# A change to a kernel

A Trainium2 kernel in raw Bass. Each change is traced through the code before it is run; then its result is given, and at the end why.

## The inputs

The reference program's inputs, by name, type and shape:

~~~text
L0_attn_x: float32 [4, 512, 128]
L0_attn_qkv_w: float32 [384, 128]
L0_attn_proj_w: float32 [128, 128]
L0_attn_proj_b: float32 [128]
L0_attn_slopes: float32 [16]
L0_ffn_w1_w: float32 [512, 128]
L0_ffn_w1_s: float32 [512]
L0_ffn_w2_w: float32 [512, 128]
L0_ffn_w2_s: float32 [512]
L0_ffn_h1_w: float32 [512, 512]
L0_ffn_h1_s: float32 [512]
L0_ffn_h2_w: float32 [512, 512]
L0_ffn_h2_s: float32 [512]
L0_ffn_w3_w: float32 [128, 512]
L0_ffn_w3_s: float32 [128]
L1_attn_ln_w: float32 [128]
L1_attn_ln_b: float32 [128]
L1_attn_proj_W: float32 [128, 128]
L1_attn_proj_b: float32 [128]
L1_attn_fconv_W: float32 [128, 128]
L1_attn_fconv_b: float32 [128]
L1_attn_bconv_W: float32 [128, 128]
L1_attn_bconv_b: float32 [128]
L1_attn_deltaBC_W: float32 [96, 128]
L1_attn_dt_W: float32 [128, 64]
L1_attn_dt_b: float32 [128]
L1_attn_A_log: float32 [128, 16]
L1_attn_D: float32 [128]
L1_ffn_w_router: float32 [8, 128]
L1_ffn_w_gate: float32 [256, 128]
L1_ffn_w_down: float32 [8, 128, 256]
L2_attn_Mq: float32 [128, 512]
L2_attn_Mk: float32 [128, 512]
L2_attn_Mv: float32 [128, 128]
L2_ffn_r1_w: float32 [64, 134]
L2_ffn_r1_b: float32 [64]
L2_ffn_r2_w: float32 [32, 64]
L2_ffn_w_up: float32 [32, 512, 128]
L2_ffn_w_down: float32 [32, 128, 256]
L2_ffn_a_up: float32 [16, 256, 128]
L2_ffn_a_down: float32 [16, 128, 128]
L3_attn_w_q: float32 [128, 128]
L3_attn_w_k: float32 [128, 128]
L3_attn_w_v: float32 [128, 128]
L3_attn_w_o: float32 [128, 128]
L3_ffn_gate_weight: float32 [8, 128]
L3_ffn_W1: float32 [8, 128, 512]
L3_ffn_b1: float32 [8, 512]
L3_ffn_W2: float32 [8, 512, 128]
L3_ffn_b2: float32 [8, 128]
L3_ffn_Ws1: float32 [128, 512]
L3_ffn_bs1: float32 [512]
L3_ffn_Ws2: float32 [512, 128]
L3_ffn_bs2: float32 [128]
~~~

## The kernel

This version passes the check below. Parts that the changes do not touch are left out, as marked.

~~~python
import concourse.bass as bass
from concourse import mybir
from contextlib import ExitStack
import numpy as np
F32 = mybir.dt.float32
BF16 = mybir.dt.bfloat16
I32 = mybir.dt.int32
U32 = mybir.dt.uint32
ALU = mybir.AluOpType
ACT = mybir.ActivationFunctionType
AX = mybir.AxisListType
B = 4
N = 512
T = B * N
C = 128
P = 128
TT = T // P
LN_EPS = 1e-5
START = 1
def cols(i, size=N):
    return bass.ds(i * size, size)
# ... lines 22 to 29 left out
    def sb(self, ctx, name, shape, dt=F32):
        return ctx.enter_context(self.nc.sbuf_tensor(name, shape, dt))
    def ps(self, ctx, name, shape, dt=F32):
        return ctx.enter_context(self.nc.psum_tensor(name, shape, dt))
    def sem(self, name, software_dma=False):
        ctx = self.ctx if self.stage_ctx is None else self.stage_ctx
        handle = ctx.enter_context(self.nc.semaphore(name))
        if not software_dma:
            self.unstarted.append(handle)
        self.stage_sems.append(handle)
        return handle
    def flag(self, name):
        return self.sem(name, software_dma=True)
# ... lines 43 to 59 left out
def layernorm_stage(core, xT, tag, out=None, prefetch=None, wide_range=False):
    out = xT if out is None else out
    nc = core.nc
    centred_ready, square_ready, var_ready, logvar_ready, rstd_ready = core.norm_sems
# ... lines 64 to 125 left out
HEADS = 16
HD = C // HEADS
# ... lines 128 to 135 left out
LEAST_AT = 96
LEAST_ROWS = 3
PAIRS_OF_TILES = QT - 1
LOWER_ROWS = LEAST_ROWS + 9 * PAIRS_OF_TILES
WINDOW = N + (QT - 1) * P
def attention_stage(core, A, xT, tag, alibi, first):
    nc = core.nc
    stacks_dram = nc.dram_tensor(f"{tag}_stacks", (2, B, C, len(Q_PARTS), N), BF16).ap()
    rows = LEAST_AT + (LOWER_ROWS if alibi else LEAST_ROWS)
    with ExitStack() as mem:
        M = {"v": core.sb(mem, f"{tag}_v", [P, TT, C]),
# ... lines 147 to 153 left out
            M["bias"] = core.sb(mem, f"{tag}_bias", [P, HEADS, WINDOW])
            M["steps"] = core.sb(mem, f"{tag}_steps", [P, P], BF16)
# ... lines 156 to 178 left out
    wproj, bproj, bias = M["wproj"], M["bproj"], M.get("bias")
# ... lines 180 to 183 left out
    v_kept = core.sem(f"{tag}_v_kept")
# ... lines 185 to 343 left out
def attend(core, A, xT, tag, stacks_dram, M):
    nc = core.nc
    qs, ks, v_all, vpad, wproj, bproj = M["qs"], M["ks"], M["v"], M["vpad"], M["wproj"], M["bproj"]
    bias = M.get("bias")
# ... lines 348 to 350 left out
    scores_ready = core.sem(f"{tag}_scores")
# ... lines 352 to 358 left out
    probs_ready = core.sem(f"{tag}_probs")
# ... lines 360 to 364 left out
    inverse_ready = core.sem(f"{tag}_inverse")
    LOADS = 2
    TAIL = QT + 2
    with ExitStack() as mem:
# ... lines 369 to 371 left out
        probs = core.sb(mem, f"{tag}_probs_sb", [P, 4, 2, N])
        values = core.sb(mem, f"{tag}_values_sb", [P, GROUPS, N])
        inverse = core.sb(mem, f"{tag}_inv", [P, 2, HEADS])
# ... lines 375 to 383 left out
        def wait(engine, semaphore, value):
            if not isinstance(value, int) or value > 0:
                engine.wait_ge(semaphore, START + value)
# ... lines 387 to 401 left out
            def steps(i, first=False, last=False):
                for g in range(GROUPS):
                    k = GROUPS * i + g
                    sp.wait_ge(least_split, START + k + 1)
                    for r in range(LEAST_ROWS):
                        sp.dma_start(qs[LEAST_AT + r:LEAST_AT + r + 1, g * GROUP:(g + 1) * GROUP, :]
                                     .rearrange("r h (t p) -> r (h t) p", p=P),
                                     least_parts[:, g % 2, r, :]).then_inc(least_placed[g % 2], 16)
                    if not (first if g < 2 else last):
                        sp.wait_ge(turned_ready, START + U * (k - 1))
                        load_stacks(sp, stacks_dram, M, (g + 2) % GROUPS, i if g < 2 else i + 1)
# ... lines 413 to 424 left out
        def _(pe):
# ... lines 426 to 482 left out
            def steps(i):
                for g in range(GROUPS):
                    for n in range(U):
                        if has_scores(i):
                            scores(i, g, n)
                        if has_turned(i, g):
                            turned(*before(i, g, 2), n)
                        if n == 0 and has_turned(i, g, 1):
                            turn_least(*before(i, g, 1))
                        if n in (1, 3) and has_turned(i, g, 3):
                            sum_values(*before(i, g, 3), KT - 1, n // 2)
                        if n % 2 == 1 and n >= 5 and has_turned(i, g):
                            sum_values(*before(i, g, 2), *divmod((n - 5) // 2, 2))
                        if g == 2 and n in (6, 9, 12, 15) and has_turned(i, 0, 1):
                            tail(i - 1, (n - 6) // 3)
                        if g == 3 and n in (3, 8) and has_turned(i, 0, 1):
                            tail(i - 1, QT + n // 8)
            run(pe, steps)
        @block.scalar
        def _(act):
            def exps(i, g, j):
# ... lines 504 to 506 left out
                nc.scalar.activation(probs[:, j % 4, :, :], t_ps[j % 2][:, :, :], ACT.Exp,
                                     scale=-1.0).then_inc(probs_ready, 1)
# ... lines 509 to 514 left out
            def steps(i):
                for g in range(GROUPS):
                    for j in range(U // 2):
                        if has_turned(i, g):
                            exps(*before(i, g, 2), j)
                        if j == 1 and has_turned(i, g, 3):
                            keep_values(*before(i, g, 3))
                        if g == 3 and j == 2 and has_turned(i, 0, 1):
                            act.wait_ge(tail_written, START + TAIL * (i - 1) + QT + 1)
                            nc.scalar.activation(headsT[:, :], tail_ps[:, :], ACT.Copy).then_inc(tail_read, 1)
            run(act, steps)
        @block.vector
        def _(dve):
# ... lines 528 to 564 left out
            def add(i):
                dve.wait_ge(tail_written, START + TAIL * (i + 1))
                nc.vector.scalar_tensor_tensor(out=xT[:, cols(i)], in0=tail_ps[:, :], scalar=bproj[:, 0:1],
                                               in1=xT[:, cols(i)], op0=ALU.add, op1=ALU.add).then_inc(tail_read, 1)
            def steps(i):
                for g in range(GROUPS):
                    for n in range(U):
                        if has_scores(i):
                            least_of(i, g, n)
                        if n < 2 and has_turned(i, g, 1):
                            for step in ((0, 1, 2), (3,))[n]:
                                split_least(*before(i, g, 1), step)
                        if has_turned(i, 0, 1):
                            if g == 2 and n in (8, 11, 14):
                                normalise(i - 1, (n - 8) // 3)
                            if g == 3 and n == 1:
                                normalise(i - 1, QT - 1)
                            if g == 3 and n == 11:
                                add(i - 1)
# ... lines 584 to 586 left out
def gated_mlp_stage(core, A, xT):
# ... lines 588 to 597 left out
    out_ready = core.sem("f0_out")
    added = core.sem("f0_added")
    with ExitStack() as mem:
# ... lines 601 to 617 left out
        def scale(n, m=0):
            return scales[:, n * HT + m:n * HT + m + 1]
# ... lines 620 to 656 left out
        def _(act):
            def silus(i):
                for m in range(HT):
                    act.wait_ge(up_ready, START + HT * i + m + 1)
                    act.wait_ge(gated_ready, START + HT * i + max(m - 1, 0))
                    nc.scalar.activation(silu[:, m % 2, :], up_ps[2 * (m % 2)][:, :], ACT.Silu,
                                         scale=scale(0, m)).then_inc(silu_ready, 1)
            def gelu1(i):
                act.wait_ge(hid2_ready, START + HT * i)
                for m in range(HT):
                    act.wait_ge(hid1_ready, START + HT * i + m + 1)
                    nc.scalar.activation(hid1[:, m, :], hid_ps[m][:, :], ACT.Gelu,
                                         scale=scale(2, m)).then_inc(gelu1_ready, 1)
            def gelu2(i):
                act.wait_ge(out_ready, START + i)
                for m in range(HT):
                    act.wait_ge(hid2_ready, START + HT * i + m + 1)
                    nc.scalar.activation(hid2[:, m, :], hid_ps[m][:, :], ACT.Gelu,
                                         scale=scale(3, m)).then_inc(gelu2_ready, 1)
# ... lines 676 to 684 left out
        def _(dve):
# ... lines 686 to 693 left out
            def add(i):
                dve.wait_ge(out_ready, START + i + 1)
                nc.vector.scalar_tensor_tensor(out=xT[:, cols(i)], in0=hid_ps[0][:, :], scalar=scale(4),
                                               in1=xT[:, cols(i)], op0=ALU.mult, op1=ALU.add).then_inc(added, 1)
# ... lines 698 to 702 left out
BRANCHES = 2
STATES = 16
DT_RANK = 64
# ... lines 706 to 715 stand in the diff
        sb = lambda name, shape, dt=F32: core.sb(mem, f"s_{name}", shape, dt)
        delta = sb("delta", [C, 2, BRANCHES, N])
        du = sb("du", [C, 2, BRANCHES, N])
        ud = sb("ud", [C, 2, N])
        z = sb("z", [C, 2, N])
        bc_parts = sb("bc_parts", [BC_PARTS * BC, 2, BRANCHES, N], BF16)
        decay = sb("decay", [C, STATES])
# ... lines 723 to 727 left out
        wdt = sb("wdt", [BRANCHES * DT_RANK, C])
        minus = sb("minus", [BRANCHES * BC, BRANCHES * BC], BF16)
        cst = sb("cst", [C, 7])
        alog = sb("alog", [C, STATES])
# ... lines 732 to 736 left out
        xp = sb("xp", [C, N])
        v = sb("v", [C, BRANCHES, N])
        e = sb("e", [C, BRANCHES, N])
        u = sb("u", [C, BRANCHES, N])
# ... lines 741 to 748 stand in the diff
        first_loaded = core.flag("s_first_loaded")
        loaded = core.flag("s_loaded")
        select_loaded = core.flag("s_select_loaded")
# ... lines 752 to 756 left out
        square_ready = core.flag("s_square")
        var_ready = core.flag("s_var")
        logvar_ready = core.flag("s_logvar")
        rstd_ready = core.flag("s_rstd")
        xn_ready = core.flag("s_xn_ready")
        xp_ps_ready = core.flag("s_xp_ps")
        xp_ready = core.flag("s_xp_ready")
        v_ps_ready = core.flag("s_v_ps")
# ... lines 765 to 773 left out
        part_ready = core.flag("s_part")
        placed = core.flag("s_placed")
        delta_ready = core.flag("s_delta_ready")
# ... lines 777 to 783 stand in the diff
        c_ready = core.flag("s_c")
        dA_ready = core.flag("s_dA_ready")
        input_ready = core.flag("s_input")
        scanned = core.flag("s_scanned")
        read_out = core.flag("s_read_out")
        summed = core.flag("s_summed")
        y_read = core.flag("s_y_read")
        def load_weights(sp):
            for dst, name in ((cst[:, :], "cst"), (wide[:, :, :], "wide"), (alog[:, :], "alog")):
                sp.dma_start(dst, A[f"s_{name}"]).then_inc(first_loaded, 16)
            for dst, name in ((wdr[:, :], "wdr"), (wbc[:, :], "wbc"), (wdt[:, :], "wdt"), (minus[:, :], "minus")):
                sp.dma_start(dst, A[f"s_{name}"]).then_inc(loaded, 16)
# ... lines 796 to 798 left out
        b_ps = core.ps(mem, "s_b_ps", [C, BRANCHES, N])
# ... lines 800 to 803 left out
        def wait(engine, semaphore, value):
            if value > 0:
                engine.wait_ge(semaphore, value)
        def steps(k):
            if k < len(FIRST_STEPS):
                return [(1, s) for s in FIRST_STEPS[k]]
            return [(j, s) for j in range(1, B) for s in [k - STATES * (j - 1) + EARLY] if 0 <= s < STEPS]
# ... lines 811 to 820 left out
        def _(pe):
            def prepare(j, s):
                if s == 1:
                    wait(pe, part_ready, BC_PARTS * j)
                    wait(pe, square_ready, j + 1)
                    nc.tensor.matmul(prep[:, :], core.avg[:, :], square[:, :], start=True,
                                     stop=True).then_inc(var_ready, 1)
                if s == 3:
                    wait(pe, bias_kept, 2)
                    wait(pe, xn_ready, j + 1)
                    nc.tensor.matmul(prep[:, :], wxp[:, :], xn[:, :], start=True, stop=True).then_inc(xp_ps_ready, 1)
                if s in (4, 5):
                    r = s - 4
                    wait(pe, xp_ready, j + 1)
# ... lines 835 to 862 stand in the diff
            def spread_b(p):
                i, n = divmod(p, STATES)
                wait(pe, placed, 16 * BRANCHES * BC_PARTS * (i + 1))
                wait(pe, b_kept, p)
                for r in range(BRANCHES):
                    last = nc.tensor.matmul(b_ps[:, r, :], select[:, n, :], bc_parts[:, i % 2, r, :],
                                            start=True, stop=True)
                last.then_inc(b_ready, 1)
            def spread_c(p):
                i, n = divmod(p, STATES)
                wait(pe, read_out, p)
                for r in range(BRANCHES):
                    last = nc.tensor.matmul(c_ps[:, r, :], select[:, STATES + n, :], bc_parts[:, i % 2, r, :],
                                            start=True, stop=True)
                last.then_inc(c_ready, 1)
            def add_up(p):
                i, n = divmod(p, STATES)
                if n == 0:
                    wait(pe, y_read, i)
# ... lines 882 to 884 left out
                for r in range(BRANCHES):
                    last = nc.tensor.matmul(y_ps[:, :], core.ident[:, :], hc[:, p % 2, r, :], start=False,
                                            stop=(n == STATES - 1 and r == BRANCHES - 1))
                last.then_inc(summed, 1)
            wait(pe, first_loaded, 48)
            nc.tensor.matmul(prep[:, 0:1], wide[:, 0, :], cst[:, 1:2], start=True, stop=True).then_inc(bias_ready, 1)
            wait(pe, bias_kept, 1)
# ... lines 892 to 905 stand in the diff
        @block.scalar
        def _(act):
            def prepare(j, s):
                if s == 0:
                    wait(act, var_ready, j)
                    nc.scalar.activation(square[:, :], xT[:, cols(j)], ACT.Square).then_inc(square_ready, 1)
                if s == 1:
                    wait(act, var_ready, j + 1)
                    nc.scalar.activation(logvar[:, :], prep[:, :], ACT.Ln,
                                         bias=core.eps[:, 0:1]).then_inc(logvar_ready, 1)
                    wait(act, logvar_ready, j + 1)
                    wait(act, xn_ready, j)
                    nc.scalar.activation(rstd[:, :], logvar[:, :], ACT.Exp, scale=-0.5).then_inc(rstd_ready, 1)
                if s == 3:
                    wait(act, bias_kept, 1)
                    wait(act, z_ready, j)
# ... lines 922 to 929 stand in the diff
                        wait(act, u_ready if n else delta_ready, j + 1 if n else j)
                    nc.scalar.activation(v[:, r, :], prep[:, :], ACT.Relu, bias=bias)
                    nc.scalar.activation(e[:, r, :], prep[:, :], ACT.Abs, bias=bias).then_inc(terms_ready, 1)
                if s in (6, 14):
# ... lines 934 to 956 stand in the diff
                wait(act, scanned, p)
                nc.scalar.activation(dA[:, :, 1:N], delta[:, i % 2, :, 1:N], ACT.Exp,
                                     scale=decay[:, n:n + 1]).then_inc(dA_ready, 1)
            nc.scalar.preload_act_table_set("natural_log_exp_and_others")
            wait(act, first_loaded, 48)
            nc.scalar.activation(decay[:, :], alog[:, :], ACT.Exp).then_inc(exp_a_ready, 1)
            for s in range(STEPS):
                prepare(0, s)
# ... lines 965 to 977 stand in the diff
        def _(pool):
            def prepare(j, s):
# ... lines 980 to 1038 stand in the diff
            nc.vector.tensor_tensor(xp_bias[:, :], prep[:, 0:1], cst[:, 2:3], ALU.add).then_inc(bias_kept, 1)
# ... lines 1040 to 1064 stand in the diff
MOE_HT = MOE_HID // P
CAPACITY = -(-T * 5 // (EXPERTS * 4))
def moe_stage(core, A, xT):
    with ExitStack() as mem:
# ... lines 1069 to 1085 left out
def moe_route(core, xT, wr, tri, ones, iota, loaded, combine):
# ... lines 1087 to 1094 left out
    with ExitStack() as mem:
# ... lines 1096 to 1104 left out
        place = core.sb(mem, "m_place", [P, TT, E])
# ... lines 1106 to 1165 left out
def moe_experts(core, xT, wg, wd, loaded, combine):
# ... lines 1167 to 1176 left out
    added = core.sem("m_added")
    with ExitStack() as mem:
# ... lines 1179 to 1218 left out
        def _(dve):
            with dve.Fori(0, B) as i:
# ... lines 1221 to 1236 left out
                nc.vector.tensor_tensor(xT[:, cols(i)], t_ps[:, :], xT[:, cols(i)], ALU.add).then_inc(added, 1)
QH = 8
QK = 64
VD = C // QH
HTOK = N // QH
Q_UNITS = QH * HTOK // P
Q_PAIRS = Q_UNITS // 2
Q_SLOTS = QH * Q_PAIRS
Q_GROUPS = B * Q_SLOTS
# ... lines 1246 to 1274 stand in the diff
        mask = core.sb(mem, "q_mask", [C, 2])
        centred = core.sb(mem, "q_xc", [C, N])
        square = core.sb(mem, "q_sq", [C, N])
        logvar = core.sb(mem, "q_lv", [C, N])
        rstd = core.sb(mem, "q_rs", [C, N])
        q = core.sb(mem, "q_q", [P, 2, QH, N])
        k = core.sb(mem, "q_k", [P, 2, QH, Q_UNITS, HTOK])
        v = core.sb(mem, "q_v", [P, 2, Q_UNITS, QH, VD])
        vs = core.sb(mem, "q_vs", [P, 2, Q_UNITS, QH, VD])
# ... lines 1284 to 1297 stand in the diff
            r = g % (Q_BANKS // 2)
            return s_ps[:, 2 * r:2 * r + 2, :]
        PROJS = QH
        @block.sync
        def _(sp):
            for dst, name in ((wqk[:, :, :], "wqk"), (wv[:, :, :], "wv"), (mask[:, :], "mask")):
                sp.dma_start(dst, A[f"q_{name}"]).then_inc(loaded, 16)
# ... lines 1305 to 1312 stand in the diff
                if s == 0:
                    wait(pe, v_kept, j)
                    nc.tensor.matmul(p_ps[:, :], core.avg[:, :], xT[:, cols(j)], start=True,
                                     stop=True).then_inc(mean_ready, 1)
                if s == 2:
                    wait(pe, square_ready, j + 1)
                    nc.tensor.matmul(p_ps[:, :], core.avg[:, :], square[:, :], start=True,
                                     stop=True).then_inc(var_ready, 1)
                if 4 <= s < 4 + PROJS:
                    n = s - 4
                    if n == 0:
                        wait(pe, normed_ready, j + 1)
                    if j > 0 or n >= Q_BANKS:
                        wait(pe, proj_kept, PROJS * j + n - (0 if j > 0 else Q_BANKS - 1))
# ... lines 1327 to 1337 left out
            def scores(g):
# ... lines 1339 to 1341 left out
                if s == 0:
                    wait(pe, proj_kept, PROJS * (i + 1))
                    wait(pe, q_copied, 16 * PROJS * (i + 1))
                wait(pe, probs_ready, 2 * (g - Q_BANKS // 2 + 1))
                banks = score_banks(g)
                for e in range(2):
                    rows = slice(e * QK, (e + 1) * QK)
                    last = nc.tensor.matmul(banks[:, e, :], k[rows, i % 2, h, 2 * t:2 * t + 2, :],
                                            q[rows, i % 2, :, tok], start=True, stop=True)
                last.then_inc(scores_ready, 1)
            def outputs(d):
                wait(pe, scaled_ready, d + 1)
                if d % Q_HALF == 0:
# ... lines 1355 to 1363 stand in the diff
            for s in range(Q_SLOTS):
# ... lines 1365 to 1374 stand in the diff
            def prepare(j, s):
                if s == 2:
                    wait(act, var_ready, j + 1)
                    nc.scalar.activation(logvar[:, :], p_ps[:, :], ACT.Ln,
                                         bias=core.eps[:, 0:1]).then_inc(logvar_ready, 1)
                    wait(act, logvar_ready, j + 1)
                    nc.scalar.activation(rstd[:, :], logvar[:, :], ACT.Exp, scale=-0.5).then_inc(rstd_ready, 1)
                if s == 4 + PROJS:
                    wait(act, v_ps_ready, j + 1)
                    nc.scalar.activation(v[:, j % 2, :, :, :],
                                         p_ps[:, :].rearrange("p (h u d) -> p u h d", h=QH, u=Q_UNITS),
                                         ACT.Copy).then_inc(v_kept, 1)
            nc.scalar.preload_act_table_set("natural_log_exp_and_others")
            for s in range(Q_SLOTS):
                prepare(0, s)
            for g in range(Q_GROUPS):
# ... lines 1391 to 1400 stand in the diff
                    prepare(g // Q_SLOTS + 1, g % Q_SLOTS)
        @block.gpsimd
        def _(pool):
            def prepare(j, s):
                if s == 1:
# ... lines 1406 to 1436 stand in the diff
            def prepare(j, s):
                if s == 0:
                    wait(dve, mean_ready, j + 1)
                    nc.vector.tensor_tensor(centred[:, :], xT[:, cols(j)], p_ps[:, :],
                                            ALU.subtract).then_inc(centred_ready, 1)
                if s == 3:
                    wait(dve, rstd_ready, j + 1)
                    nc.vector.tensor_tensor(xT[:, cols(j)], centred[:, :], rstd[:, :],
# ... lines 1445 to 1450 stand in the diff
                nc.vector.scalar_tensor_tensor(out=x, in0=o_ps[:, :, 0, :], scalar=mask[:, 0:1], in1=x,
                                               op0=ALU.mult, op1=ALU.add).then_inc(even_added, 1)
                wait(dve, even_added, n + 1)
                nc.vector.scalar_tensor_tensor(out=x, in0=o_ps[:, :, 1, :], scalar=mask[:, 1:2], in1=x,
                                               op0=ALU.mult, op1=ALU.add).then_inc(added, 1)
            for s in range(Q_SLOTS):
                prepare(0, s)
            wait(dve, loaded, 48)
# ... lines 1459 to 1477 stand in the diff
X_INTER = 256
X_ROUTER = C // 2
PART_ROWS = 32
STAT_ROWS = 3 * PART_ROWS
# ... lines 1482 to 1521 left out
def sparse_stats(core, xT, r1x, r1s, r1b, pick, loaded, xt, hT):
# ... lines 1523 to 1525 left out
    mean_ready = core.sem("x_mean")
    centred_ready = core.sem("x_centred")
# ... lines 1528 to 1536 left out
    with ExitStack() as mem:
# ... lines 1538 to 1544 left out
        b_ps = core.ps(mem, "x_b_ps", [P, T])
# ... lines 1546 to 1611 left out
def sparse_route(core, A, xt, hT, weight, slot, slots_dram, results_dram, dispatched):
    nc = core.nc
    E = X_EXPERTS
    loaded = core.sem("x_r2_loaded")
# ... lines 1616 to 1626 left out
    with ExitStack() as mem:
# ... lines 1628 to 1632 left out
        probs = core.sb(mem, "x_probs", [P, TT, E])
# ... lines 1634 to 1911 left out
def choice_stage(core, A, xT):
    with ExitStack() as mem:
        M = {"gates": core.sb(mem, "c_gates", [GATE_ROWS, T]),
# ... lines 1915 to 1927 left out
        loaded = core.sem("c_loaded")
# ... lines 1929 to 1942 left out
def choice_route(core, xT, M, wr, tri, ones, ones_b, bits, unit, loaded, shared_loaded):
# ... lines 1944 to 1966 left out
    with ExitStack() as mem:
# ... lines 1968 to 1982 left out
        before = core.sb(mem, "c_before", [P, E])
# ... lines 1984 to 2042 left out
        def _(act):
# ... lines 2044 to 2046 left out
            def chunk(i):
                for m in range(CH_HT):
# ... lines 2049 to 2052 left out
                    nc.scalar.activation(hid[:, m, :], up_ps[m % 2][:, :], ACT.Gelu_apprx_tanh,
                                         bias=b1[:, E, m:m + 1]).then_inc(gelu_ready, 1)
# ... lines 2055 to 2142 left out
def choice_experts(core, A, xT, M, w_loaded):
# ... lines 2144 to 2148 left out
    loaded = core.sem("c_b_loaded")
# ... lines 2150 to 2154 left out
    added = core.sem("c_added")
    with ExitStack() as mem:
# ... lines 2157 to 2199 left out
        def _(act):
            with act.Fori(0, B) as i:
                for e in range(E):
                    for m in range(CH_HT):
# ... lines 2204 to 2207 left out
                        nc.scalar.activation(hid[:, e % 2, m, :], up_ps[u % RING][:, :], ACT.Gelu_apprx_tanh,
                                             bias=b1[:, e, m:m + 1]).then_inc(gelu_ready, 1)
# ... lines 2210 to 2222 left out
def rope_tables(angles, order):
# ... lines 2224 to 2226 left out
    scale = np.float32(-(HD ** -0.5))
    one = np.stack([cos * scale, sin * scale, cos, sin], 1).astype(np.float32)
# ... lines 2229 to 2234 left out
    L = {}
# ... lines 2236 to 2263 left out
    L = {}
# ... lines 2265 to 2269 left out
def lay_ssm(I):
    L = {}
# ... lines 2272 to 2276 left out
    L["s_cst"] = np.stack([S[n] for n in ("ln_w", "ln_b", "proj_b", "fconv_b", "bconv_b", "dt_b", "D")], 1)
    L["s_alog"] = S["A_log"]
    L["s_minus"] = -np.eye(BRANCHES * BC).astype(mybir.dt.np(BF16))
    rows = np.arange(3 * BC)[:, None, None] % BC == np.arange(BC)[None, :, None]
    L["s_select"] = np.broadcast_to(rows, (3 * BC, BC, P)).astype(mybir.dt.np(BF16))
    return L
def lay_moe(I):
    L = {}
    L["m_wr"] = I["L1_ffn_w_router"].T
    L["m_iota"] = np.broadcast_to(np.arange(EXPERTS, dtype=np.float32), (P, TT, EXPERTS))
    L["m_wg"] = I["L1_ffn_w_gate"].T
    L["m_wd"] = I["L1_ffn_w_down"].transpose(2, 0, 1).reshape(MOE_HT, P, EXPERTS * C).transpose(1, 0, 2)
# ... lines 2289 to 2296 stand in the diff
def lay_sparse(I):
    L = {}
    S = {k[7:]: a for k, a in I.items() if k.startswith("L2_ffn_")}
    L["x_wu"] = S["w_up"].transpose(2, 0, 1)
    L["x_wd"] = S["w_down"].reshape(X_EXPERTS, C, X_INTER // P, P).transpose(3, 0, 2, 1)
# ... lines 2302 to 2317 left out
    L = {}
# ... lines 2319 to 2326 left out
    L = {}
# ... lines 2328 to 2356 left out
    L = {"x": I["L0_attn_x"].reshape(T, C).T,
         "tri": (np.arange(P)[:, None] <= np.arange(P)[None, :]).astype(np.float32),
         "ones": np.ones((P, P), np.float32)}
# ... lines 2360 to 2362 left out
def network(nc, A, out):
    with ExitStack() as ctx:
        core = Core(nc, ctx)
        xT = core.sb(ctx, "xT", [C, T])
        core.ident = core.sb(ctx, "ident", [P, P])
        core.avg = core.sb(ctx, "avg", [P, P])
        core.eps = core.sb(ctx, "eps", [P, 1])
        core.one = core.sb(ctx, "one", [P, 1])
        core.centre = core.sb(ctx, "centre", [P, P])
        core.ones_row = core.sb(ctx, "ones_row", [P, N])
        loaded = core.sem("x_loaded")
# ... lines 2374 to 2414 left out
~~~

## The check

Each version is built for the chip and then run in the instruction-level simulator with its race detector on. The run must end, and the outputs must be finite and agree with the reference within bounds. A version can fail by a data race, a semaphore race, a deadlock, NaN or inf, wrong values, a read of memory that it has not written, or a refusal by the build. The simulator fills memory that was never written with NaN and refuses most reads of bytes that still belong to an earlier tile. The race detector takes semaphore waits and drains, with what follows from them, as order. Queue order serves between TensorE's matmuls and transposes, except in the row-tile case below; on another engine it does not order a compute instruction's write after an earlier compute instruction's read, whatever the distance. It also counts as data races, when nothing orders them, two engines on one PSUM bank and 32-partition quadrant, reads included; two matmuls from different row tiles of one tiling mode into one bank and quadrant; and two Pool instructions in which different Q7 cores both read or both write the same 16 partitions, the cores being counted from each operand's start partition. A wait on an engine's compute instruction covers its earlier compute instructions. Most reads of SBUF or PSUM bytes last written under another tensor's name are refused, padding included.

## Change 1, to the kernel above

~~~diff
--- before.py
+++ after.py
@@ -706,10 +706,11 @@
 BC = 2 * STATES
 BC_PARTS = 3
 PAIRS = B * STATES
-STEPS = 17
-EARLY = 2
-FIRST_STEPS = ((0, 1), (2, 3))
-LEAD = 3
+STEPS = 18
+EARLY = 4
+FIRST_STEPS = ((0, 1), (2, 3), (4, 5), (6, 7))
+B_RING = 4
+IN_RING = 3
 def ssm_stage(core, A, xT):
     nc = core.nc
     with ExitStack() as mem:
@@ -741,8 +742,10 @@
         rank = sb("rank", [BRANCHES * DT_RANK, N])
         parts = sb("parts", [BRANCHES * BC, BC_PARTS, N], BF16)
         sigmoid = sb("sigmoid", [C, N])
-        bs = sb("bs", [C, LEAD, BRANCHES, N])
-        dbu = sb("dbu", [C, 2, BRANCHES, N])
+        below = sb("below", [C, N])
+        doubled = sb("doubled", [C, 2, N])
+        bs = sb("bs", [C, B_RING, BRANCHES, N])
+        dbu = sb("dbu", [C, IN_RING, BRANCHES, N])
         h = sb("h", [C, 2, BRANCHES, N])
         hc = sb("hc", [C, 2, BRANCHES, N])
         yz = sb("yz", [C, N])
@@ -777,7 +780,12 @@
         du_ready = core.flag("s_du_ready")
         z_ready = core.flag("s_z_ready")
         gate_exp_ready = core.flag("s_gate_exp")
+        gate_abs_ready = core.flag("s_gate_abs")
+        gate_log_ready = core.flag("s_gate_log")
         gate_sum_ready = core.flag("s_gate_sum")
+        below_ready = core.flag("s_below_ready")
+        doubled_ready = core.flag("s_doubled_ready")
+        added_up = core.flag("s_added_up")
         sigmoid_ready = core.flag("s_sigmoid")
         b_ready = core.flag("s_b")
         b_kept = core.flag("s_b_kept")
@@ -835,28 +843,28 @@
                     wait(pe, terms_ready, 4 * j + r)
                     nc.tensor.matmul(prep[:, :], wide[:, 1 + r, :], xp[:, :], start=True,
                                      stop=True).then_inc(v_ps_ready, 1)
-                if s == 8:
+                if s == 9:
                     wait(pe, loaded, 64)
                     wait(pe, u_ready, j + 1)
                     for r in range(BRANCHES):
                         last = nc.tensor.matmul(prep[r * DT_RANK:(r + 1) * DT_RANK, :], wdr[:, :], u[:, r, :],
                                                 start=True, stop=True)
                     last.then_inc(rank_ps_ready, 1)
-                if s in (9, 10):
-                    r = s - 9
+                if s in (10, 11):
+                    r = s - 10
                     rows = slice(r * DT_RANK, (r + 1) * DT_RANK)
                     wait(pe, rank_ready, j + 1)
                     wait(pe, terms_ready, 4 * j + 2 + r)
                     nc.tensor.matmul(prep[:, :], wdt[rows, :], rank[rows, :], start=True,
                                      stop=True).then_inc(v_ps_ready, 1)
-                if s == 11:
+                if s == 12:
                     wait(pe, terms_ready, 4 * j + 4)
                     for r in range(BRANCHES):
                         last = nc.tensor.matmul(prep[r * BC:(r + 1) * BC, :], wbc[:, 0:BC], u[:, r, :], start=True,
                                                 stop=True)
                     last.then_inc(bc_ps_ready, 1)
-                if s in (12, 13):
-                    n = s - 12
+                if s in (13, 14):
+                    n = s - 13
                     wait(pe, part_ready, BC_PARTS * j + n + 1)
                     nc.tensor.matmul(prep[0:BRANCHES * BC, :], minus[:, :], parts[:, n, :], start=False,
                                      stop=True, skip_group_check=True).then_inc(bc_ps_ready, 1)
@@ -892,14 +900,14 @@
             for s in range(STEPS):
                 prepare(0, s)
             wait(pe, select_loaded, 16)
-            for p in range(LEAD):
+            for p in range(B_RING):
                 spread_b(p)
             for k in range(PAIRS):
                 spread_c(k)
                 if k > 0:
                     add_up(k - 1)
-                if k + LEAD < PAIRS:
-                    spread_b(k + LEAD)
+                if k + B_RING < PAIRS:
+                    spread_b(k + B_RING)
                 for j, s in steps(k):
                     prepare(j, s)
             add_up(PAIRS - 1)
@@ -922,8 +930,8 @@
                     wait(act, xp_ps_ready, j + 1)
                     nc.scalar.activation(xp[:, :], prep[:, :], ACT.Identity,
                                          bias=xp_bias[:, 0:1]).then_inc(xp_ready, 1)
-                if s in (4, 5, 9, 10):
-                    n = {4: 0, 5: 1, 9: 2, 10: 3}[s]
+                if s in (4, 5, 10, 11):
+                    n = {4: 0, 5: 1, 10: 2, 11: 3}[s]
                     r, bias = n % 2, cst[:, 3 + n:4 + n] if n < 2 else cst[:, 5:6]
                     wait(act, v_ps_ready, 4 * j + n + 1)
                     if n % 2 == 0:
@@ -934,23 +942,42 @@
                     n = 2 * j + (0 if s == 6 else 1)
                     wait(act, terms_ready, 2 * n + 2)
                     nc.scalar.activation(e[:, :, :], e[:, :, :], ACT.Exp, scale=-1.0).then_inc(exp_ready, 1)
+                if s in (7, 15):
+                    n = 2 * j + (0 if s == 7 else 1)
                     wait(act, exp_ready, n + 1)
                     nc.scalar.activation(e[:, :, :], e[:, :, :], ACT.Ln, bias=core.one[:, 0:1]).then_inc(log_ready, 1)
-                if s == 7:
-                    wait(act, z_ready, j)
-                    nc.scalar.activation(sigmoid[:, :], xp[:, :], ACT.Exp, scale=-1.0).then_inc(gate_exp_ready, 1)
+                if s == 3:
+                    wait(act, sigmoid_ready, j)
+                    wait(act, xp_ready, j + 1)
+                    nc.scalar.activation(sigmoid[:, :], xp[:, :], ACT.Abs).then_inc(gate_abs_ready, 1)
                 if s == 8:
+                    wait(act, gate_abs_ready, j + 1)
+                    nc.scalar.activation(sigmoid[:, :], sigmoid[:, :], ACT.Exp, scale=-1.0).then_inc(gate_exp_ready, 1)
+                if s == 11:
+                    wait(act, gate_exp_ready, j + 1)
+                    nc.scalar.activation(sigmoid[:, :], sigmoid[:, :], ACT.Ln,
+                                         bias=core.one[:, 0:1]).then_inc(gate_log_ready, 1)
+                if s == 12:
+                    wait(act, gate_sum_ready, j)
+                    nc.scalar.activation(below[:, :], xp[:, :], ACT.Relu, scale=-1.0).then_inc(below_ready, 1)
+                if s == 16:
+                    wait(act, gate_sum_ready, j + 1)
+                    nc.scalar.activation(sigmoid[:, :], sigmoid[:, :], ACT.Exp, scale=-1.0).then_inc(sigmoid_ready, 1)
+                if s == 17:
+                    wait(act, added_up, j - 1)
+                    nc.scalar.activation(doubled[:, j % 2, :], xT[:, cols(j)], ACT.Copy, scale=2.0).then_inc(doubled_ready, 1)
+                if s == 9:
                     wait(act, rank_ps_ready, j + 1)
                     nc.scalar.activation(rank[:, :], prep[:, :], ACT.Copy).then_inc(rank_ready, 1)
-                if s in (11, 12, 13):
-                    n = s - 11
+                if s in (12, 13, 14):
+                    n = s - 12
                     wait(act, bc_ps_ready, BC_PARTS * j + n + 1)
                     wait(act, placed, 16 * BRANCHES * (BC_PARTS * (j - 1) + n + 1))
                     nc.scalar.activation(parts[:, n, :], prep[0:BRANCHES * BC, :], ACT.Copy).then_inc(part_ready, 1)
             def keep_b(p):
                 wait(act, b_ready, p + 1)
-                wait(act, input_ready, p - LEAD + 1)
-                nc.scalar.activation(bs[:, p % LEAD, :, :], b_ps[:, :, :], ACT.Copy).then_inc(b_kept, 1)
+                wait(act, input_ready, p - B_RING + 1)
+                nc.scalar.activation(bs[:, p % B_RING, :, :], b_ps[:, :, :], ACT.Copy).then_inc(b_kept, 1)
             def decays(p):
                 i, n = divmod(p, STATES)
                 wait(act, delta_ready, i + 1)
@@ -965,13 +992,13 @@
             wait(act, decay_signed, 1)
             wait(act, firsts_zeroed, 1)
             decays(0)
-            for p in range(LEAD):
+            for p in range(B_RING):
                 keep_b(p)
             for k in range(PAIRS):
                 if k + 1 < PAIRS:
                     decays(k + 1)
-                if k + LEAD < PAIRS:
-                    keep_b(k + LEAD)
+                if k + B_RING < PAIRS:
+                    keep_b(k + B_RING)
                 for j, s in steps(k):
                     prepare(j, s)
         @block.gpsimd
@@ -980,59 +1007,63 @@
                 if s == 2:
                     wait(pool, rstd_ready, j + 1)
                     nc.gpsimd.tensor_tensor(xn[:, :], xT[:, cols(j)], rstd[:, :], ALU.mult).then_inc(xn_ready, 1)
-                if s == 7:
+                if s == 8:
                     wait(pool, log_ready, 2 * j + 1)
                     nc.gpsimd.tensor_tensor(u[:, :, :], v[:, :, :], e[:, :, :], ALU.add).then_inc(u_ready, 1)
-                if s == 8:
+                if s == 9:
                     wait(pool, u_ready, j + 1)
                     nc.gpsimd.tensor_tensor(ud[:, j % 2, :], u[:, 0, :], u[:, 1, :], ALU.add).then_inc(usum_ready, 1)
-                if s == 9:
+                if s == 10:
                     wait(pool, usum_ready, j + 1)
                     nc.gpsimd.tensor_scalar(ud[:, j % 2, :], ud[:, j % 2, :], cst[:, 6:7], None,
                                             ALU.mult).then_inc(ud_ready, 1)
-                if s == 10:
-                    wait(pool, gate_exp_ready, j + 1)
-                    nc.gpsimd.tensor_scalar(sigmoid[:, :], sigmoid[:, :], 1.0, None, ALU.add).then_inc(gate_sum_ready, 1)
-                if s == 12:
+                if s == 13:
+                    wait(pool, below_ready, j + 1)
+                    wait(pool, gate_log_ready, j + 1)
+                    nc.gpsimd.tensor_tensor(sigmoid[:, :], sigmoid[:, :], below[:, :],
+                                            ALU.add).then_inc(gate_sum_ready, 1)
+                if s == 17:
                     wait(pool, sigmoid_ready, j + 1)
                     wait(pool, y_read, j - 1)
                     nc.gpsimd.tensor_tensor(z[:, j % 2, :], xp[:, :], sigmoid[:, :], ALU.mult).then_inc(z_ready, 1)
-                if s == 15:
+                if s == 16:
                     wait(pool, log_ready, 2 * j + 2)
                     nc.gpsimd.tensor_tensor(delta[:, j % 2, :, :], v[:, :, :], e[:, :, :],
                                             ALU.add).then_inc(delta_ready, 1)
-                if s == 16:
+                if s == 17:
                     wait(pool, delta_ready, j + 1)
                     nc.gpsimd.tensor_tensor(du[:, j % 2, :, :], delta[:, j % 2, :, :], u[:, :, :],
                                             ALU.mult).then_inc(du_ready, 1)
+            def add_gated(i):
+                wait(pool, y_read, i + 1)
+                wait(pool, doubled_ready, i + 1)
+                nc.gpsimd.tensor_tensor(xT[:, cols(i)], doubled[:, i % 2, :], yz[:, :], ALU.add).then_inc(added_up, 1)
             def inputs(p):
                 i = p // STATES
                 wait(pool, du_ready, i + 1)
                 wait(pool, b_kept, p + 1)
-                wait(pool, scanned, p - 1)
-                nc.gpsimd.tensor_tensor(dbu[:, p % 2, :, :], du[:, i % 2, :, :], bs[:, p % LEAD, :, :],
+                wait(pool, scanned, p - IN_RING + 1)
+                nc.gpsimd.tensor_tensor(dbu[:, p % IN_RING, :, :], du[:, i % 2, :, :], bs[:, p % B_RING, :, :],
                                         ALU.mult).then_inc(input_ready, 1)
             for s in range(STEPS):
                 prepare(0, s)
             inputs(0)
+            inputs(1)
             for k in range(PAIRS):
-                if k + 1 < PAIRS:
-                    inputs(k + 1)
+                if k + 2 < PAIRS:
+                    inputs(k + 2)
+                if k % STATES == 1 and k > STATES:
+                    add_gated(k // STATES - 1)
                 for j, s in steps(k):
                     prepare(j, s)
+            add_gated(B - 1)
         @block.vector
         def _(dve):
-            def prepare(j, s):
-                if s == 11:
-                    wait(dve, gate_sum_ready, j + 1)
-                    nc.vector.reciprocal(sigmoid[:, :], sigmoid[:, :]).then_inc(sigmoid_ready, 1)
             def gate(i):
                 wait(dve, summed, STATES * (i + 1))
                 wait(dve, z_ready, i + 1)
+                wait(dve, added_up, i)
                 nc.vector.tensor_tensor(yz[:, :], y_ps[:, :], z[:, i % 2, :], ALU.mult).then_inc(y_read, 1)
-                wait(dve, y_read, i + 1)
-                nc.vector.scalar_tensor_tensor(out=xT[:, cols(i)], in0=xT[:, cols(i)], scalar=2.0, in1=yz[:, :],
-                                               op0=ALU.mult, op1=ALU.add)
             nc.vector.memset(dA[:, :, 0:1], 0.0).then_inc(firsts_zeroed, 1)
             wait(dve, first_loaded, 48)
             wait(dve, bias_ready, 1)
@@ -1040,25 +1071,21 @@
             nc.vector.tensor_scalar(wxp[:, :], wide[:, 0, :], cst[:, 0:1], None, ALU.mult).then_inc(bias_kept, 1)
             wait(dve, exp_a_ready, 1)
             nc.vector.tensor_scalar(decay[:, :], decay[:, :], -1.0, None, ALU.mult).then_inc(decay_signed, 1)
-            for s in range(STEPS):
-                prepare(0, s)
             for k in range(PAIRS):
                 wait(dve, input_ready, k + 1)
                 wait(dve, read_out, k - 1)
                 wait(dve, dA_ready, k + 1)
                 nc.vector.tensor_tensor_scan(h[:, k % 2, :, :].rearrange("p r t -> p (r t)"),
                                              dA[:, :, :].rearrange("p r t -> p (r t)"),
-                                             dbu[:, k % 2, :, :].rearrange("p r t -> p (r t)"), 0.0,
+                                             dbu[:, k % IN_RING, :, :].rearrange("p r t -> p (r t)"), 0.0,
                                              ALU.mult, ALU.add).then_inc(scanned, 1)
                 wait(dve, scanned, k + 1)
                 wait(dve, c_ready, k + 1)
                 wait(dve, summed, k - 1)
                 nc.vector.tensor_tensor(hc[:, k % 2, :, :], c_ps[:, :, :], h[:, k % 2, :, :],
                                         ALU.mult).then_inc(read_out, 1)
-                if k % STATES == 1 and k > STATES:
+                if k % STATES == 0 and k > 0:
                     gate(k // STATES - 1)
-                for j, s in steps(k):
-                    prepare(j, s)
             gate(B - 1)
 EXPERTS = 8
 MOE_HID = 256
@@ -1246,29 +1273,30 @@
 Q_HEADS = B * QH
 Q_BANKS = 6
 Q_HALF = QH // 2
+Q_RING = 3
 def query_softmax_stage(core, A, xT):
     nc = core.nc
-    loaded = core.sem("q_loaded")
-    mean_ready = core.sem("q_mean")
-    centred_ready = core.sem("q_centred")
-    square_ready = core.sem("q_square")
-    var_ready = core.sem("q_var")
-    logvar_ready = core.sem("q_logvar")
-    rstd_ready = core.sem("q_rstd")
-    normed_ready = core.sem("q_normed")
-    proj_ready = core.sem("q_proj")
-    proj_kept = core.sem("q_proj_kept")
-    q_copied = core.sem("q_q_copied")
-    v_ps_ready = core.sem("q_v_ps")
-    v_kept = core.sem("q_v_kept")
-    scores_ready = core.sem("q_scores")
-    most_ready = core.sem("q_most")
-    probs_ready = core.sem("q_probs")
-    inverse_ready = core.sem("q_inverse")
-    scaled_ready = core.sem("q_scaled")
-    out_ready = core.sem("q_out")
-    even_added = core.sem("q_even_added")
-    added = core.sem("q_added")
+    loaded = core.flag("q_loaded")
+    mean_ready = core.flag("q_mean")
+    centred_ready = core.flag("q_centred")
+    square_ready = core.flag("q_square")
+    var_ready = core.flag("q_var")
+    logvar_ready = core.flag("q_logvar")
+    rstd_ready = core.flag("q_rstd")
+    normed_ready = core.flag("q_normed")
+    proj_ready = core.flag("q_proj")
+    proj_kept = core.flag("q_proj_kept")
+    q_copied = core.flag("q_q_copied")
+    v_ps_ready = core.flag("q_v_ps")
+    v_kept = core.flag("q_v_kept")
+    scores_ready = core.flag("q_scores")
+    most_ready = core.flag("q_most")
+    probs_ready = core.flag("q_probs")
+    inverse_ready = core.flag("q_inverse")
+    scaled_ready = core.flag("q_scaled")
+    out_ready = core.flag("q_out")
+    even_added = core.flag("q_even_added")
+    added = core.flag("q_added")
     with ExitStack() as mem:
         wqk = core.sb(mem, "q_wqk", [C, 2, QH * QK])
         wv = core.sb(mem, "q_wv", [C, 2, QK])
@@ -1284,14 +1312,14 @@
         most = core.sb(mem, "q_most_sb", [P, Q_GROUPS, 2])
         sums = core.sb(mem, "q_sums", [P, Q_HEADS, Q_UNITS])
         inverse = core.sb(mem, "q_inv", [P, Q_HEADS, Q_UNITS])
-        probs = core.sb(mem, "q_probs_sb", [P, 2, Q_UNITS, N])
+        probs = core.sb(mem, "q_probs_sb", [P, Q_RING, Q_UNITS, N])
         s_ps = core.ps(mem, "q_s_ps", [P, Q_BANKS, N])
         o_ps = core.ps(mem, "q_o_ps", [C, Q_HALF, 2, HTOK])
         p_ps = core.ps(mem, "q_p_ps", [P, N])
         block = mem.enter_context(core.block())
         def wait(engine, semaphore, value):
             if value > 0:
-                engine.wait_ge(semaphore, START + value)
+                engine.wait_ge(semaphore, value)
         def proj_bank(j, n):
             return s_ps[:, n % Q_BANKS, :] if j == 0 else p_ps[:, :]
         def score_banks(g):
@@ -1305,8 +1333,8 @@
             for j in range(B):
                 for b in range(Q_UNITS):
                     wait(sp, proj_kept, PROJS * j + b + 1)
-                    sp.dma_start(q[QK:P, j % 2, 2 * b, :], q[0:QK, j % 2, 2 * b, :]).then_inc(q_copied, 16)
-                    sp.dma_start(q[0:QK, j % 2, 2 * b + 1, :], q[QK:P, j % 2, 2 * b + 1, :]).then_inc(q_copied, 16)
+                    sp.dma_start(q[QK:P, j % 2, Q_HALF + b, :], q[0:QK, j % 2, b, :]).then_inc(q_copied, 16)
+                    sp.dma_start(q[0:QK, j % 2, Q_HALF + b, :], q[QK:P, j % 2, b, :]).then_inc(q_copied, 16)
         @block.tensor
         def _(pe):
             def prepare(j, s):
@@ -1355,9 +1383,10 @@
                     wait(pe, added, d // Q_HALF)
                 for u in range(Q_UNITS):
                     for b in range(4):
+                        place = (2 * b + Q_HALF * (u % 2)) % QH
                         last = nc.tensor.matmul(o_ps[b * 32:(b + 1) * 32, d % Q_HALF, :, :],
                                                 vs[:, d % 2, u, 2 * b:2 * b + 2, :],
-                                                probs[:, d % 2, u, 2 * b * HTOK:2 * (b + 1) * HTOK],
+                                                probs[:, d % Q_RING, u, place * HTOK:(place + 2) * HTOK],
                                                 start=(u == 0), stop=(u == Q_UNITS - 1))
                 last.then_inc(out_ready, 1)
             wait(pe, loaded, 48)
@@ -1365,10 +1394,11 @@
                 prepare(0, s)
             for g in range(Q_GROUPS):
                 scores(g)
-                if g % Q_PAIRS == 1 and g > Q_PAIRS:
-                    outputs(g // Q_PAIRS - 1)
+                if g % Q_PAIRS == 1 and g > 2 * Q_PAIRS:
+                    outputs(g // Q_PAIRS - 2)
                 if g // Q_SLOTS + 1 < B:
                     prepare(g // Q_SLOTS + 1, g % Q_SLOTS)
+            outputs(Q_HEADS - 2)
             outputs(Q_HEADS - 1)
         @block.scalar
         def _(act):
@@ -1391,10 +1421,10 @@
                 d, t = divmod(g, Q_PAIRS)
                 wait(act, most_ready, g + 1)
                 if t == 0:
-                    wait(act, out_ready, d - 1)
+                    wait(act, out_ready, d - Q_RING + 1)
                 for e in range(2):
                     u = 2 * t + e
-                    nc.scalar.activation(probs[:, d % 2, u, :], score_banks(g)[:, e, :], ACT.Exp,
+                    nc.scalar.activation(probs[:, d % Q_RING, u, :], score_banks(g)[:, e, :], ACT.Exp,
                                          bias=most[:, g, e:e + 1],
                                          accum_out=sums[:, d, u:u + 1]).then_inc(probs_ready, 1)
                 if g // Q_SLOTS + 1 < B:
@@ -1406,31 +1436,31 @@
                     wait(pool, centred_ready, j + 1)
                     nc.gpsimd.tensor_tensor(square[:, :], centred[:, :], centred[:, :],
                                             ALU.mult).then_inc(square_ready, 1)
+            def scale(d):
+                wait(pool, v_kept, d // QH + 1)
+                wait(pool, inverse_ready, d + 1)
+                wait(pool, out_ready, d - 1)
+                nc.gpsimd.tensor_tensor(
+                    vs[:, d % 2, :, :, :], v[:, d // QH % 2, :, :, :],
+                    inverse[:, d, :].unsqueeze(2).unsqueeze(3).to_broadcast([P, Q_UNITS, QH, VD]),
+                    ALU.mult).then_inc(scaled_ready, 1)
             for s in range(Q_SLOTS):
                 prepare(0, s)
             for g in range(Q_GROUPS):
                 d, t = divmod(g, Q_PAIRS)
-                if t == Q_PAIRS - 1:
-                    wait(pool, v_kept, d // QH + 1)
-                    wait(pool, inverse_ready, d + 1)
-                    wait(pool, out_ready, d - 1)
-                    nc.gpsimd.tensor_tensor(
-                        vs[:, d % 2, :, :, :], v[:, d // QH % 2, :, :, :],
-                        inverse[:, d, :].unsqueeze(2).unsqueeze(3).to_broadcast([P, Q_UNITS, QH, VD]),
-                        ALU.mult).then_inc(scaled_ready, 1)
+                if t == 1 and d > 0:
+                    scale(d - 1)
                 if g // Q_SLOTS + 1 < B:
                     prepare(g // Q_SLOTS + 1, g % Q_SLOTS)
+            scale(Q_HEADS - 1)
         @block.vector
         def _(dve):
             def keep(j, n):
                 wait(dve, proj_ready, PROJS * j + n + 1)
                 a, b = divmod(n, Q_UNITS)
                 if a == 0:
-                    for e in range(2):
-                        rows = slice(e * QK, (e + 1) * QK)
-                        last = nc.vector.tensor_scalar(q[rows, j % 2, 2 * b + e, :], proj_bank(j, n)[rows, :],
-                                                       QK ** -0.5, None, ALU.mult)
-                    last.then_inc(proj_kept, 1)
+                    nc.vector.tensor_scalar(q[:, j % 2, b, :], proj_bank(j, n), QK ** -0.5, None,
+                                            ALU.mult).then_inc(proj_kept, 1)
                 else:
                     nc.vector.tensor_copy(k[:, j % 2, :, b, :],
                                           proj_bank(j, n).rearrange("p (h t) -> p h t", h=QH)).then_inc(proj_kept, 1)
@@ -1445,6 +1475,9 @@
                                             ALU.mult).then_inc(normed_ready, 1)
                 if 4 <= s < 4 + PROJS:
                     keep(j, s - 4)
+            def invert(d):
+                wait(dve, probs_ready, Q_UNITS * (d + 1))
+                nc.vector.reciprocal(inverse[:, d, :], sums[:, d, :]).then_inc(inverse_ready, 1)
             def add(n):
                 wait(dve, out_ready, Q_HALF * (n + 1))
                 x = xT[:, cols(n, Q_HALF * HTOK)].rearrange("p (h t) -> p h t", h=Q_HALF)
@@ -1459,19 +1492,17 @@
             for g in range(Q_GROUPS):
                 i, s = divmod(g, Q_SLOTS)
                 d, t = divmod(g, Q_PAIRS)
-                if i + 1 < B and s > 0:
-                    prepare(i + 1, s - 1)
                 wait(dve, scores_ready, g + 1)
                 nc.vector.tensor_reduce(most[:, g, :], score_banks(g), axis=AX.X, op=ALU.max,
                                         negate=True).then_inc(most_ready, 1)
-                if t == 0 and d > 0:
-                    wait(dve, probs_ready, Q_UNITS * d)
-                    nc.vector.reciprocal(inverse[:, d - 1, :], sums[:, d - 1, :]).then_inc(inverse_ready, 1)
-                if t == 0 and d > Q_HALF and d % Q_HALF == 1:
+                if t == 1 and d > 0:
+                    invert(d - 1)
+                if t == 0 and d > Q_HALF + 1 and d % Q_HALF == 2:
                     add(d // Q_HALF - 1)
-            wait(dve, probs_ready, Q_UNITS * Q_HEADS)
-            nc.vector.reciprocal(inverse[:, Q_HEADS - 1, :], sums[:, Q_HEADS - 1, :]).then_inc(inverse_ready, 1)
-            add(B * QH // Q_HALF - 1)
+                if i + 1 < B:
+                    prepare(i + 1, s)
+            invert(Q_HEADS - 1)
+            add(Q_HEADS // Q_HALF - 1)
 X_EXPERTS = 32
 X_CAP = T * 5 // (4 * X_EXPERTS)
 X_GROUPS = 16
@@ -2289,8 +2320,9 @@
     return L
 def lay_query_softmax(I):
     L = {}
-    L["q_wqk"] = np.stack([I["L2_attn_Mq"], I["L2_attn_Mk"]], 1)
-    L["q_wv"] = I["L2_attn_Mv"].reshape(C, 2, 2, 2, VD).transpose(0, 2, 1, 3, 4).reshape(C, 2, QK)
+    w = np.stack([I["L2_attn_Mq"], I["L2_attn_Mk"]], 1)
+    L["q_wqk"] = w.reshape(C, 2, 2, 4, QK).transpose(0, 1, 3, 2, 4).reshape(C, 2, QH * QK)
+    L["q_wv"] = I["L2_attn_Mv"].reshape(C, 2, 2, 2, VD).transpose(0, 3, 2, 1, 4).reshape(C, 2, QK)
     odd = np.arange(C) // VD % 2
     L["q_mask"] = np.stack([1 - odd, odd], 1).astype(np.float32)
     return L
~~~

### Trace

1. Hunks in order.
- Constants: `STEPS` 18, `EARLY` 4, four `FIRST_STEPS`; `B_RING` 4 and `IN_RING` 3 replace `LEAD` and the 2-deep `dbu`.
- SSM buffers `below`, `doubled`, larger `bs` and `dbu`; five new flags.
- PE `prepare`: rank, delta and B/C slots move one later; `spread_b` leads by 4.
- ACT: Ln moves to slots 7 and 15; the gate becomes Abs, Exp, Ln, Relu, Exp; `doubled` is made at 17; rings resized.
- Pool: slots moved, `add_gated` added, `inputs` leads by 2. DVE: `prepare` removed, `gate` moved to k%16==0.
- Query stage: `sem` becomes `flag`, START dropped; `probs` ring of 3; q layout, `place`, outputs one head later, `scale`, `invert`, DVE preparation at slot s.
- `lay_query_softmax`: head order of `q_wqk` and `q_wv`.

2. Schedule of `steps`. k=0..3 give j=1, slots 0..7. k=4 gives s=8, and k=13 gives s=17. For j=2, s=k-12, so slot 0 is at k=12, beside (1,16). For j=3, slot 17 is at k=45. No slot is skipped or repeated.

3. PE's `prep` bank. Slot 9 waits `u_ready`, which follows `log_ready` 2j+1 and so the earlier Relu/Abs reads. Slots 10 and 11 wait `rank_ready` and `terms_ready` 4j+2+r; slot 12 waits 4j+4; slots 13 and 14 wait `part_ready`. Could j=2 slot 1 (k=13) break the `start=False` group of j=1? That group ended at k=10, and slot 1 waits `part_ready` 6. Closed.

4. First pass, j=0, for deadlock. ACT 7 (Ln) feeds Pool 8 (`u`), which feeds PE 9 and ACT 9 and 10. ACT 12 (`below`) feeds Pool 13, which waits `below_ready` and `gate_log_ready` 1; ACT 16 waits `gate_sum_ready` 1; Pool 17 waits `sigmoid_ready` 1. ACT 15 feeds Pool 16. Every wait points to an earlier or equal slot, with no cycle.

5. `sigmoid`, `below`, `xp`. Is Abs(j) able to overwrite `sigmoid` while Pool's z(j-1) reads it? ACT's other slot 3 block, earlier in queue, has `wait(act, z_ready, j)`. Each in-place ACT step waits the previous one's flag. `below` is rewritten after `gate_sum_ready` j. `xp` is rewritten after `z_ready` j, whose chain includes the Relu, and PE's reads are covered by `v_ps_ready`. The arithmetic is exp(-(relu(-x)+ln(1+exp(-|x|)))), which is the sigmoid. The exponent is never positive. The Trainium skill's ScalarE page lists relu, copy, identity and abs as filler in every table set, so the preloaded exp and ln set serves them.

6. `e`, `v`, `u`, `delta`. Slot 4 waits `delta_ready` j, slot 10 `u_ready` j+1. Delta for j=2 (k=28) overwrites half 0, read by `decays(0..15)`. Its only new wait is `log_ready` 6, issued by ACT at k=27 after `decays(28)`; a wait covers ACT's earlier instructions. `du[0]` at k=29 follows Pool's `inputs(31)`, whose `scanned` 29 implies `input_ready` 29. Both close.

7. Rings. `keep_b(4)` overwrites `bs[0]` after `input_ready` 1; `keep_b(63)` after 60, meaning `inputs(59)`, same slot 3. `inputs(3)` overwrites `dbu[0]` after `scanned` 1; `inputs(63)` after 61, pair 60, same slot 0. DVE reads `k % IN_RING`. Startup: PE `spread_b(1)` waits `b_kept` 1, and ACT reaches `keep_b(0)` after `decays(0)`, which needs only Pool and DVE startup work.

8. `bc_parts`. `spread_b(16)` at k=12 needs `placed` 192; ACT makes the last part of j=1 at k=10, before it. The j=2 parts start at k=24, while the last read of half 0 is `spread_c(15)`. The SP lines are left out; their loop is untouched. ACT's `placed` waits for j are already met because `b_ready` of that period followed the full count of the preceding chunk. No fault.

9. `gate` and `add_gated`. DVE k=16 waits `summed` 16; PE does `add_up(15)` in its own k=16 after `spread_c(16)`, which needs `read_out` 16, from DVE k=15. PE's `add_up(16)` waits `y_read` 1, given by that gate. Pool at k=17 runs `inputs(19)` (`scanned` 17, DVE k=16) and then `add_gated(0)`. Gate(1) at k=32 waits `added_up` 1; the final gate(3) waits 3, given at Pool k=49. ACT (2,17) at k=29 waits `added_up` 1, given at k=17. No cycle.
   Who else reads `xT[:, cols(i)]`? ACT's square and doubled reads are covered by `doubled_ready` i+1; Pool's own `xn` read is covered through `y_read`, which follows `z_ready` and the whole projection chain. `yz` is rewritten only after `added_up` i, `doubled` after j-1. The result is still 2x+yz.

10. Query layout. The reshape puts head b in the low half of block b and head 4+b in the high half. DVE writes slots 0..3 across 128 partitions; the DMAs put head b in the high half of slot 4+b and head 4+b in the low half. Is the e=1 half out of order? It is rotated by four, and `place = (2*b + 4*(u%2)) % 8` gives 4,6,0,2 for odd u, undoing it. Row sums and maxima do not depend on column order. Key unit (t,e), local block bl, now holds head 4e+2t+bl; `q_wv` is split as (e,t,bl,d) and moved to (bl,t,e,d). The former split was (t,bl,e), moved to the same order. Consistent, though the value matmul is left out. `place+2` never exceeds 8.

11. Query copies. SP waits `proj_kept` 8j+b+1, which now means the one instruction covering both halves. Scores wait `q_copied` 128(i+1), all eight DMAs, the full increments that the Trainium skill's DMA page asks for. Reuse of q half j%2 comes after PE's scores of j, since keep waits `proj_ready` of a later PE instruction.

12. Outputs. `outputs(0)` is at g=5; `scale(0)` and `invert(0)` at g=3, needing `probs_ready` 4 from g=0,1. ACT d=3 (g=6) reuses ring 0 after `out_ready` 1; d=31 (g=62) waits 29, and `outputs(28)` is at g=61, whose scores need only probabilities through g=58. The tail issues 30 and 31 after `scale(30)` at g=63 and `scale(31)`; the latter needs `out_ready` 30, met by `outputs(29)` at g=63. `vs` reuse has `out_ready` d-1.
    `add(0)` is at g=12 with `out_ready` 4 (`outputs(3)`, g=11); `outputs(4)` at g=13 waits `added` 1. The last in-loop add is 6 at g=60, then 7. The shared PSUM bank is therefore not read and written together.

13. Preparation overlap. DVE slot 0 at g=0 feeds Pool 1, PE 2, ACT 2, DVE 3, PE 4. PE's slot 5 waits `keep(j,0)` at DVE g=4, whose reduce needs `scores(4)`, already issued. v half 0 is rewritten by ACT at g=28; `scale(7)` was consumed by `outputs(7)` at PE g=19, before the value projection that ACT waits for. The last keep of j=1 is at g=11, before `scores(16)`.

14. Flags. The helper now waits for plain `value`, matching unstarted flags, as the SSM stage uses them. The left-out query lines may hold other waits; nothing printed adds START there. Each flag keeps a single producer. SBUF growth is 14 KiB and 8 KiB in separate stages, far from a full partition by the visible shapes.

15. No fault was found. The riskiest new access is Pool's write of `xT[:, cols(i)]`, closed by `wait(pool, doubled_ready, i + 1)` with `wait(pool, y_read, i + 1)`. Second is the rotated q order, closed by `place`. The remaining doubt lies in left-out lines. The forecast is a pass.

Verdict before the run: it passes the check (chance of passing: 85 in 100).

### Result

The version passed the check. It also gave the right result on a Trainium2 chip.

## Why change 1 passed

A near version deadlocked:

~~~text
DeadlockException: Deadlock detected!
simulate(): machine quiescent with 5 timeline(s) still parked — deadlock:
  Core 0: PE waits for SP, SP waits for ACT, ACT waits for PE.
  The program has branches, so an instruction said to be still to come may never run.
  Core 0: PE is stuck at I-4066 (EventSemaphore, just before kernel.py:876): s_placed (Sem181) is 160 and must be >= 192. SP I-3844 (DMACopy, kernel.py:826) would add 16, but SP is stuck at it; 13 more instructions would add to it.
[cut]
~~~

From that version to this one:

~~~diff
--- before.py
+++ after.py
@@ -708,6 +708,6 @@
 PAIRS = B * STATES
 STEPS = 18
-EARLY = 2
-FIRST_STEPS = ((0, 1), (2, 3))
+EARLY = 4
+FIRST_STEPS = ((0, 1), (2, 3), (4, 5), (6, 7))
 B_RING = 4
 IN_RING = 3
@@ -744,5 +744,5 @@
         sigmoid = sb("sigmoid", [C, N])
         below = sb("below", [C, N])
-        doubled = sb("doubled", [C, N])
+        doubled = sb("doubled", [C, 2, N])
         bs = sb("bs", [C, B_RING, BRANCHES, N])
         dbu = sb("dbu", [C, IN_RING, BRANCHES, N])
@@ -966,5 +966,5 @@
                 if s == 17:
                     wait(act, added_up, j - 1)
-                    nc.scalar.activation(doubled[:, :], xT[:, cols(j)], ACT.Copy, scale=2.0).then_inc(doubled_ready, 1)
+                    nc.scalar.activation(doubled[:, j % 2, :], xT[:, cols(j)], ACT.Copy, scale=2.0).then_inc(doubled_ready, 1)
                 if s == 9:
                     wait(act, rank_ps_ready, j + 1)
@@ -1038,5 +1038,5 @@
                 wait(pool, y_read, i + 1)
                 wait(pool, doubled_ready, i + 1)
-                nc.gpsimd.tensor_tensor(xT[:, cols(i)], doubled[:, :], yz[:, :], ALU.add).then_inc(added_up, 1)
+                nc.gpsimd.tensor_tensor(xT[:, cols(i)], doubled[:, i % 2, :], yz[:, :], ALU.add).then_inc(added_up, 1)
             def inputs(p):
                 i = p // STATES
~~~

PE issues in program order, and in trip k it runs `spread_b(k + B_RING)` before `prepare(j, s)`. So `spread_b(16)` runs in trip 12 and waits for `placed` 16·2·3·2 = 192, which is all 12 copies of chunks 0 and 1. The sixth part needs PE's own slot 14 of j=1 (`bc_ps_ready`), then ACT's copy, then SP's two DMAs. With `EARLY = 4`, s = k + 4 for j=1, so slot 14 runs in trip 10, two trips before the wait.

The near version has `EARLY = 2`. Slot 14 then falls in trip 12, behind `spread_b(16)` in the same queue. PE waits for SP, SP for ACT and ACT for PE. The message shows `s_placed` at 160, or ten copies, so exactly the two copies of the sixth part are missing. One stuck copy plus 13 more make the 14 left of 24. The stuck SP copy is likely the first of that part.

The deciding rule comes from the code: a producer must precede, in its own queue, any wait that needs its result. The chip run also gave the right result.

The trace in hindsight. The forecast was right. Step 8 decided it: `spread_b(16)` at k=12 needs 192, and the last part of j=1 is made at k=10. Step 2's schedule supplies those trips. Step 15 named the write of `xT[:, cols(i)]` as riskiest, while the near run broke at the `placed` wait, a margin of two trips. Steps 8, 10 and 14 rested partly on left-out lines: the SP loop, the value matmul and the remaining query waits. The pass settles these doubts for this version.

To carry over. When a change deepens a ring or adds slots to a software pipeline, compute the trip in which the leading consumer waits for the next chunk and check that the last producing slot on that same engine comes earlier in its queue.
